# A change to a kernel

A Trainium2 kernel in Tile for eight cores. Each change is traced through the code before it is run; then its result is given, and at the end why.

## The inputs

From the reference program:

~~~python
kernel_name = 'mk_prb_d1_jaxref_r8_591e25'
~~~

The reference program's inputs, by name, type and shape, before any split over the cores:

~~~text
L0_attn_x: bfloat16 [8, 256, 128]
L0_attn_WQ: bfloat16 [16, 8, 128]
L0_attn_WK: bfloat16 [16, 8, 128]
L0_attn_WV: bfloat16 [16, 8, 128]
L0_attn_WO: bfloat16 [128, 128]
L0_attn_gamma: bfloat16 [128]
L0_attn_beta: bfloat16 [128]
L0_ffn_expert_tokens: bfloat16 [8, 128]
L0_ffn_W1: bfloat16 [8, 128, 512]
L0_ffn_b1: bfloat16 [8, 512]
L0_ffn_W2: bfloat16 [8, 512, 512]
L0_ffn_b2: bfloat16 [8, 512]
L0_ffn_W3: bfloat16 [8, 512, 128]
L0_ffn_b3: bfloat16 [8, 128]
~~~

## The kernel

This version passes the check below.

~~~python
import ml_dtypes
import numpy as np
from concourse import mybir
BF = mybir.dt.bfloat16
F32 = mybir.dt.float32
I32 = mybir.dt.int32
U32 = mybir.dt.uint32
ALU = mybir.AluOpType
ACTF = mybir.ActivationFunctionType
AX = mybir.AxisListType
ET = mybir.EngineType
CORES = ("core_a", "core_b", "hbm")
GROUP = [list(range(8))]
B = 8
S = 256
D = 128
H = 512
E = 8
NH = 16
DH = 8
CAP = 96
HC = CAP // 2
PAD = 98
ROUNDS = -(-S // CAP)
EPS = 1e-5
MAGIC = 0x5F3759DF
def input_shard_spec():
    return {
        "L0_attn_x": (CORES, None, None),
        "L0_ffn_W1": (CORES, None, None),
        "L0_ffn_b1": (CORES, None),
        "L0_ffn_W2": (CORES, None, None),
        "L0_ffn_b2": (CORES, None),
        "L0_ffn_W3": (CORES, None, None),
    }
def _consts():
    cols, at = [], {}
    def put(name, a):
        a = np.asarray(a, np.float32)
        at[name] = (sum(c.shape[1] for c in cols), a.shape[1])
        cols.append(a)
    p = np.arange(128)
    perm = np.zeros((128, 128))
    for m in range(64):
        perm[2 * m + 1, 2 * m] = -1.0
        perm[2 * m, 2 * m + 1] = 1.0
    put("perm", perm)
    blk = p[:, None] // DH == p[None, :] // DH
    put("center", np.eye(128) - blk / DH)
    put("slot", (p[:, None] % 32 // 8 == np.arange(4)[None, :]))
    head = p // DH
    decay = 1.0 - 2.0 ** (-5.0 - head.astype(np.float64))
    put("blockdiag", blk * (decay**128)[:, None])
    freq = 10.0 ** (-4.0 * (np.arange(0, DH, 2) / DH))
    ang = np.arange(S)[None, :] * freq[(p % DH) // 2][:, None]
    local = (np.arange(S) % 128)[None, :]
    up = decay[:, None] ** local
    down = decay[:, None] ** (-local)
    early = sum(c.shape[1] for c in cols)
    put("qcos", np.cos(ang) * up)
    put("qsin", np.sin(ang) * up)
    put("kcos", np.cos(ang) * down)
    put("ksin", np.sin(ang) * down)
    return np.concatenate(cols, 1).astype(ml_dtypes.bfloat16), at, early
def kernel(tc, ins, outs):
    nc = tc.nc
    table, at, early = _consts()
    ctab = nc.inline_tensor(table, name="ctab")
    out = outs[0][:, :, :]
    def flat(t):
        return t[(slice(None),) * len(t.shape)].flatten()
    with (
        tc.sbuf_pool(name="const", bufs=1) as cp,
        tc.sbuf_pool(name="work", bufs=1) as wp,
        tc.psum_pool(name="mm", bufs=3) as pmm,
        tc.psum_pool(name="sm", bufs=3) as psm,
        tc.psum_pool(name="acc", bufs=1) as pacc,
        tc.manual_schedule(engines={ET.PE, ET.Activation, ET.DVE, ET.SP}),
    ):
        def mm(name, shape, dt=F32):
            return pmm.tile(shape, dt, name=name, tag="mm")
        def sm(name, shape, dt=F32):
            return psm.tile(shape, dt, name=name, tag="sm")
        x_nat = cp.tile([128, 2, D], BF, name="x_nat")
        nc.sync.dma_start(x_nat[:], ins["L0_attn_x"][0].rearrange("(p t) d -> p t d", t=2))
        et = cp.tile([8, D], BF, name="et")
        nc.scalar.dma_start(et[:], ins["L0_ffn_expert_tokens"][:, :])
        ct = cp.tile([128, early], BF, name="ct")
        nc.sync.dma_start(ct[:], ctab[:, :early])
        wqkv = cp.tile([128, 3, D], BF, name="wqkv")
        for i, n in enumerate(("WQ", "WK", "WV")):
            nc.sync.dma_start(wqkv[:, i, :], flat(ins["L0_attn_" + n]).rearrange("(p d) -> p d", d=D))
        rotab = cp.tile([128, 4, S], BF, name="rotab")
        nc.sync.dma_start(rotab[:], ctab[:, early:].rearrange("p (i s) -> p i s", i=4))
        w1 = cp.tile([128, H], BF, name="w1")
        nc.sync.dma_start(w1[:], ins["L0_ffn_W1"][0])
        w2 = cp.tile([128, 4, H], BF, name="w2")
        nc.sync.dma_start(w2[:], ins["L0_ffn_W2"][0].rearrange("(k p) h -> p k h", p=128))
        w3 = cp.tile([128, 4, D], BF, name="w3")
        nc.sync.dma_start(w3[:], ins["L0_ffn_W3"][0].rearrange("(k p) d -> p k d", p=128))
        wo = cp.tile([128, D], BF, name="wo")
        nc.sync.dma_start(wo[:], ins["L0_attn_WO"][:, :])
        b3 = cp.tile([8, D], BF, name="b3")
        nc.sync.dma_start(b3[:], ins["L0_ffn_b3"][:, :])
        ones = cp.tile([128, 128], BF, name="ones")
        nc.vector.memset(ones[:], 1.0)
        eps = cp.tile([128, 1], F32, name="eps")
        nc.vector.memset(eps[:], EPS)
        ident = cp.tile([128, 128], BF, name="ident")
        nc.gpsimd.affine_select(
            ident[:], ones[:], pattern=[[-1, 128]], compare_op=ALU.is_equal, fill=0.0, base=0, channel_multiplier=1
        )
        cmat = cp.tile([128, 128], BF, name="cmat")
        nc.vector.tensor_scalar(cmat[:], ident[:], 1.0 / D, None, ALU.subtract)
        upper = cp.tile([128, 128], BF, name="upper")
        nc.gpsimd.affine_select(
            upper[:], ones[:], pattern=[[1, 128]], compare_op=ALU.is_ge, fill=0.0, base=0, channel_multiplier=-1
        )
        iota8 = cp.tile([128, 8], BF, name="iota8")
        nc.gpsimd.iota(iota8[:], [[1, 8]], base=0, channel_multiplier=0, allow_small_or_imprecise_dtypes=True)
        iota = cp.tile([128, CAP, E], BF, name="iota")
        nc.gpsimd.iota(iota[:], [[1, CAP], [0, E]], base=1, channel_multiplier=0, allow_small_or_imprecise_dtypes=True)
        rows = cp.tile([10, 128], BF, name="rows")
        nc.gpsimd.dma_start(rows[0:4, :], flat(ins["L0_ffn_b1"]).rearrange("(r c) -> r c", c=128))
        nc.gpsimd.dma_start(rows[4:8, :], flat(ins["L0_ffn_b2"]).rearrange("(r c) -> r c", c=128))
        nc.gpsimd.dma_start(rows[8:9, :], flat(ins["L0_attn_gamma"]).rearrange("(r c) -> r c", c=128))
        nc.gpsimd.dma_start(rows[9:10, :], flat(ins["L0_attn_beta"]).rearrange("(r c) -> r c", c=128))
        dummy = cp.tile([128, 1], F32, name="dummy")
        nc.scalar.activation(dummy[:], eps[:], ACTF.Sqrt)
        def c(name):
            lo, n = at[name]
            return ct[:, lo : lo + n]
        ps_f = [pacc.tile([128, D], F32, name=f"ps_f{t}") for t in range(2)]
        def warm(n):
            for _ in range(n):
                nc.tensor.matmul(ps_f[0][:], ones[:], ones[:], start=True, stop=True, skip_group_check=True)
        warm(16)
        ps_x = sm("ps_x", [128, 2, 128], BF)
        for t in range(2):
            nc.tensor.transpose(ps_x[:, t, :], x_nat[:, t, :], ident[:])
        ps_e = sm("ps_e", [128, 8], BF)
        nc.tensor.transpose(ps_e[:], et[:], ident[0:8, 0:8])
        xT = wp.tile([128, 2, 128], BF, name="xT")
        nc.scalar.copy(xT[:], ps_x[:])
        st = wp.tile([128, 2, 6], F32, name="st")
        mv = wp.tile([128, 2, 2], F32, name="mv")
        nc.vector.bn_stats(st[:, 0, :], x_nat[:, 0, :])
        eT = wp.tile([128, 8], BF, name="eT")
        nc.vector.tensor_copy(eT[:], ps_e[:])
        warm(3)
        ps_ec = sm("ps_ec", [128, 8])
        nc.tensor.matmul(ps_ec[:], cmat[:], eT[:], start=True, stop=True)
        nc.vector.bn_stats(st[:, 1, :], x_nat[:, 1, :])
        ecT = wp.tile([128, 2, 8], BF, name="ecT")
        nc.vector.tensor_copy(ecT[:, 0, :], ps_ec[:])
        nc.vector.tensor_tensor(ecT[:, 1, :], ps_ec[:], ecT[:, 0, :], ALU.subtract)
        for t in range(2):
            nc.vector.bn_aggr(mv[:, t, :], st[:, t, :])
        std = wp.tile([128, 2], F32, name="std")
        nc.scalar.activation(std[:], mv[:, :, 1], ACTF.Sqrt, bias=eps[:])
        nc.scalar.activation(dummy[:], eps[:], ACTF.Gelu)
        warm(5)
        ps_s = sm("ps_s", [128, 2, 8])
        for i in range(2):
            for t in range(2):
                nc.tensor.matmul(
                    ps_s[:, t, :], xT[:, t, :], ecT[:, i, :], start=(i == 0 and t == 0), stop=(i == 1),
                    skip_group_check=True,
                )
        ps_w = mm("ps_w", [128, 2, 256])
        for i in range(2):
            nc.tensor.matmul(ps_w[:, i, 0:128], wqkv[:, i, :], ident[:], start=True, stop=True)
            nc.tensor.matmul(ps_w[:, i, 128:256], wqkv[:, i, :], c("perm"), start=True, stop=True)
        wT = cp.tile([128, 2, 256], BF, name="wT")
        nc.scalar.copy(wT[:], ps_w[:])
        ps_v = sm("ps_v", [128, 128])
        nc.tensor.matmul(ps_v[:], wqkv[:, 2, :], c("center"), start=True, stop=True)
        wvT = cp.tile([128, 128], BF, name="wvT")
        nc.scalar.copy(wvT[:], ps_v[:])
        mx = wp.tile([128, 2, 8], F32, name="mx")
        ix = wp.tile([128, 2, 8], U32, name="ix")
        for t in range(2):
            nc.vector.max(mx[:, t, :], ps_s[:, t, :])
        for t in range(2):
            nc.vector.max_index(ix[:, t, :], mx[:, t, :], ps_s[:, t, :])
        eq = wp.tile([128, 2, 2, 8], BF, name="eq")
        nc.vector.tensor_tensor(
            eq[:],
            iota8[:].unsqueeze(1).unsqueeze(1).to_broadcast([128, 2, 2, 8]),
            ix[:, :, 0:2].unsqueeze(3).to_broadcast([128, 2, 2, 8]),
            ALU.is_equal,
        )
        rstd = wp.tile([128, 2], F32, name="rstd")
        nc.vector.reciprocal(rstd[:], std[:])
        mask = wp.tile([128, 2, 8], BF, name="mask")
        nc.vector.tensor_tensor(mask[:], eq[:, :, 0, :], eq[:, :, 1, :], ALU.add)
        nmr = wp.tile([128, 2], F32, name="nmr")
        nc.vector.scalar_tensor_tensor(nmr[:], mv[:, :, 0], -1.0, rstd[:], ALU.mult, ALU.mult)
        xn = wp.tile([128, 2, D], BF, name="xn")
        for t in range(2):
            nc.scalar.activation(
                xn[:, t, :], x_nat[:, t, :], ACTF.Identity, scale=rstd[:, t : t + 1], bias=nmr[:, t : t + 1]
            )
        warm(3)
        ps_p = sm("ps_p", [128, 2, 8])
        for i in range(2):
            nc.tensor.matmul(
                ps_p[:, 0:2, :], upper[:], eq[:, :, i, :], start=(i == 0), stop=False, skip_group_check=True
            )
        for i in range(2):
            nc.tensor.matmul(
                ps_p[:, 1, :], ones[:], eq[:, 0, i, :], start=False, stop=(i == 1), skip_group_check=True
            )
        val = wp.tile([128, 2, 8], BF, name="val")
        nc.vector.tensor_tensor(val[:], ps_p[:, 0:2, :], mask[:], ALU.mult)
        ps_m = sm("ps_m", [128, 8])
        nc.tensor.matmul(ps_m[:], ones[:], mask[:, 0, :], start=True, stop=False)
        nc.tensor.matmul(ps_m[:], ones[:], mask[:, 1, :], start=False, stop=True)
        warm(4)
        ps_n = sm("ps_n", [128, 2, 128], BF)
        for t in range(2):
            nc.tensor.transpose(ps_n[:, t, :], xn[:, t, :], ident[:])
        xnT = wp.tile([128, S], BF, name="xnT")
        nc.scalar.copy(xnT[:].rearrange("d (p t) -> d t p", t=2), ps_n[:])
        send = {}
        def one_hot(r, vals):
            P = wp.tile([128, 2, CAP, E], BF, name=f"P{r}", tag="P" + "x" * bool(r))
            for t in range(2):
                nc.vector.tensor_tensor(
                    P[:, t, :, :], iota[:], vals[:, t, :].unsqueeze(1).to_broadcast([128, CAP, E]), ALU.is_equal
                )
            return P
        def compact(r, P):
            ps_g = [mm(f"ps_g{r}{h}", [128, HC, E]) for h in range(2)]
            for t in range(2):
                for h in range(2):
                    nc.tensor.matmul(
                        ps_g[h][:], xn[:, t, :], P[:, t, h * HC : (h + 1) * HC, :], start=(t == 0), stop=(t == 1)
                    )
            sd = send[r]
            nc.vector.tensor_copy(sd[:, :, 0:HC].rearrange("p e c -> p c e"), ps_g[0][:])
            nc.scalar.copy(sd[:, :, HC:CAP].rearrange("p e c -> p c e"), ps_g[1][:])
        def dispatch(r):
            recv = wp.tile([128, B, PAD], BF, name=f"recv{r}", tag="recv" + "x" * bool(r))
            with tc.collective(replica_groups=GROUP, shared_outs=[recv[:]], sems=1) as cc:
                n = cc.remote_dma_broadcast_einops(
                    recv[:], send[r][:], remote_sem=cc.sems[0], rearrange="R p S f -> S p R f"
                )
                cc.wait_inc(cc.sems[0], n, acquire=[recv[:]])
            return recv
        P = one_hot(0, val)
        send[0] = wp.tile([128, E, PAD], BF, name="send0")
        nc.gpsimd.memset(send[0][:, :, CAP + 1], 0.0)
        nc.vector.reduce_max(send[0][:, :, CAP], ps_m[:].unsqueeze(1).to_broadcast([128, 8, 8]), axis=AX.X)
        compact(0, P)
        recv = dispatch(0)
        ps_q = mm("ps_q", [128, 2, S])
        for j in range(2):
            nc.tensor.matmul(ps_q[:, j, :], wT[:, 0, j * 128 : j * 128 + 128], xnT[:], start=True, stop=True)
        ps_kk = sm("ps_kk", [128, 2, S])
        for j in range(2):
            nc.tensor.matmul(ps_kk[:, j, :], wT[:, 1, j * 128 : j * 128 + 128], xnT[:], start=True, stop=True)
        ps_vv = sm("ps_vv", [128, 2, 128])
        for t in range(2):
            nc.tensor.matmul(ps_vv[:, t, :], xnT[:, t * 128 : t * 128 + 128], wvT[:], start=True, stop=True)
        ps_r = sm("ps_r", [128, 10], BF)
        nc.tensor.transpose(ps_r[:], rows[:], ident[0:10, 0:10])
        v = wp.tile([128, 2, 128], BF, name="v")
        nc.scalar.copy(v[:], ps_vv[:])
        bcol = cp.tile([128, 10], F32, name="bcol")
        nc.scalar.copy(bcol[:], ps_r[:])
        slot32 = cp.tile([128, 4], F32, name="slot32")
        nc.scalar.copy(slot32[:], c("slot"))
        mT = wp.tile([8, 2, 128], BF, name="mT")
        ps_mt = sm("ps_mt", [8, 2, 128], BF)
        for t in range(2):
            nc.tensor.transpose(ps_mt[:, t, :], mask[:, t, :], ident[:])
        nc.scalar.activation(mT[:], ps_mt[:], ACTF.Copy, scale=0.5)
        warm(16)
        for t in range(2):
            nc.tensor.matmul(ps_f[t][:], ident[:], x_nat[:, t, :], start=True, stop=False, skip_group_check=True)
            nc.tensor.matmul(ps_f[t][:], mT[:, t, :], b3[:], start=False, stop=False, skip_group_check=True)
        prod, rot = {}, {}
        for i, ps in enumerate((ps_q, ps_kk)):
            prod[i] = wp.tile([128, 2, S], BF, name=f"prod{i}")
            nc.vector.tensor_tensor(prod[i][:], ps[:], rotab[:, 2 * i : 2 * i + 2, :], ALU.mult)
        for i in range(2):
            rot[i] = wp.tile([128, S], BF, name=f"rot{i}")
        qT, kT = rot[0], rot[1]
        qm = wp.tile([128, 4, S], BF, name="qm")
        nc.vector.tensor_tensor(qT[:], prod[0][:, 0, :], prod[0][:, 1, :], ALU.add)
        nc.vector.tensor_scalar(qm[:, 0, :], qT[:], slot32[:, 0:1], None, ALU.mult)
        for i in range(2, 4):
            nc.scalar.activation(qm[:, i, :], qT[:], ACTF.Copy, scale=slot32[:, i : i + 1])
        nc.vector.tensor_tensor(kT[:], prod[1][:, 0, :], prod[1][:, 1, :], ALU.add)
        nc.vector.tensor_scalar(qm[:, 1, :], qT[:], slot32[:, 1:2], None, ALU.mult)
        PTs = {}
        def transposed(r, P, evac):
            PT = wp.tile([CAP, E, 2, 128], BF, name=f"PT{r}", tag="PT" + "x" * bool(r))
            for q in range(4):
                pt = mm(f"pt{r}{q}", [CAP, 2, 2, 128], BF)
                for e in range(2):
                    for t in range(2):
                        nc.tensor.transpose(pt[:, e, t, :], P[:, t, :, 2 * q + e], ident[:])
                evac[q](PT[:, 2 * q : 2 * q + 2, :, :], pt[:])
            PTs[r] = PT
        vcopy, acopy = nc.vector.tensor_copy, nc.scalar.copy
        A = wp.tile([128, 2, NH, 128], BF, name="A")
        def scores(t, g):
            ps = sm(f"ps_a{t}{g}", [128, 4, 128])
            nc.tensor.matmul(
                ps[:], kT[32 * g : 32 * g + 32, t * 128 : t * 128 + 128],
                qm[32 * g : 32 * g + 32, :, t * 128 : t * 128 + 128], start=True, stop=True,
            )
            nc.vector.tensor_tensor(
                A[:, t, 4 * g : 4 * g + 4, :], ps[:], upper[:].unsqueeze(1).to_broadcast([128, 4, 128]), ALU.mult
            )
        ktok = wp.tile([128, 128], BF, name="ktok")
        state = wp.tile([128, 128], BF, name="state")
        def state_of_first(step):
            if step == 0:
                ps_k = sm("ps_k", [128, 128], BF)
                nc.tensor.transpose(ps_k[:], kT[:, 0:128], ident[:])
                nc.vector.tensor_copy(ktok[:], ps_k[:])
            else:
                ps_st = sm("ps_st", [128, 128])
                nc.tensor.matmul(ps_st[:], ktok[:], v[:, 0, :], start=True, stop=True)
                nc.vector.tensor_tensor(state[:], ps_st[:], c("blockdiag"), ALU.mult)
        def mlp(r, between=lambda key: None):
            rv = recvs[r]
            x_ = "x" * bool(r)
            h1 = wp.tile([128, 4, 2, 4 * CAP], BF, name=f"h1_{r}", tag="h1" + x_)
            h2 = wp.tile([128, 4, 2, 4 * CAP], BF, name=f"h2_{r}", tag="h2" + x_)
            y = wp.tile([CAP, B, D], BF, name=f"y{r}", tag="y" + x_)
            for h in range(2):
                for m in range(4):
                    ps = mm(f"ps1_{r}{h}{m}", [128, 4 * CAP])
                    nc.tensor.matmul(
                        ps[:], w1[:, m * 128 : m * 128 + 128], rv[:, 4 * h : 4 * h + 4, :CAP], start=True, stop=True
                    )
                    nc.scalar.activation(h1[:, m, h, :], ps[:], ACTF.Gelu, bias=bcol[:, m : m + 1])
                    between((1, h, m))
            for h in range(2):
                for m in range(4):
                    ps = mm(f"ps2_{r}{h}{m}", [128, 4 * CAP])
                    for k in range(4):
                        nc.tensor.matmul(
                            ps[:], w2[:, k, m * 128 : m * 128 + 128], h1[:, k, h, :], start=(k == 0), stop=(k == 3)
                        )
                    nc.scalar.activation(h2[:, m, h, :], ps[:], ACTF.Gelu, bias=bcol[:, 4 + m : 5 + m])
                    between((2, h, m))
            for i, (lo, hi) in enumerate(((0, 4), (4, 6), (6, 8))):
                ps = mm(f"ps3_{r}{i}", [CAP, hi - lo, D])
                for b in range(lo, hi):
                    for k in range(4):
                        nc.tensor.matmul(
                            ps[:, b - lo, :], h2[:, k, b // 4, b % 4 * CAP : (b % 4 + 1) * CAP], w3[:, k, :],
                            start=(k == 0), stop=(k == 3),
                        )
                if i < 2:
                    nc.vector.tensor_scalar(y[:, lo:hi, :], ps[:], 0.5, None, ALU.mult)
                else:
                    nc.scalar.activation(y[:, lo:hi, :], ps[:], ACTF.Copy, scale=0.5)
                between((3, i, 0))
            return y
        def send_back(r, y):
            yr = wp.tile([CAP, E, D], BF, name=f"yr{r}", tag="yr" + "x" * bool(r))
            with tc.collective(replica_groups=GROUP, shared_outs=[yr[:]], sems=1) as cc:
                n = cc.remote_dma_broadcast_einops(
                    yr[:], y[:], remote_sem=cc.sems[0], rearrange="R p S f -> S p R f"
                )
                cc.wait_inc(cc.sems[0], n, acquire=[yr[:]])
            return yr
        recvs = {0: recv}
        def combine(r, yr, last):
            for t in range(2):
                for e in range(E):
                    nc.tensor.matmul(
                        ps_f[t][:], PTs[r][:, e, t, :], yr[:, e, :], start=False,
                        stop=(last and e == E - 1), skip_group_check=True,
                    )
        rn = wp.tile([128, 2, 128], BF, name="rn")
        ps_R = {}
        ss = wp.tile([128, 2, NH], F32, name="ss")
        def retain(t):
            ps = ps_R[t] = sm(f"ps_R{t}", [128, 128])
            if t:
                nc.tensor.matmul(ps[:], qT[:, 128:256], state[:], start=True, stop=False)
            for h in range(NH):
                nc.tensor.matmul(
                    ps[:, 8 * h : 8 * h + 8], A[:, t, h, :], v[:, t, 8 * h : 8 * h + 8],
                    start=(t == 0 and h == 0), stop=(h == NH - 1),
                )
            sq = wp.tile([128, 128], F32, name=f"sq{t}")
            nc.scalar.activation(sq[:], ps[:], ACTF.Square)
            nc.vector.reduce_sum(ss[:, t, :], sq[:].rearrange("p (h u) -> p h u", u=DH), axis=AX.X)
        def normalise():
            ve = wp.tile([128, 2, NH], F32, name="ve")
            nc.vector.tensor_scalar(ve[:], ss[:], 1.0 / DH, EPS, ALU.mult, ALU.add)
            sh = wp.tile([128, 2, NH], I32, name="sh")
            nc.vector.tensor_scalar(sh[:], ve[:].bitcast(I32), 1, None, ALU.logical_shift_right)
            g = wp.tile([128, 2, NH], I32, name="g0")
            nc.vector.tensor_scalar(g[:], sh[:], -1.0, float(MAGIC), ALU.mult, ALU.add)
            cur = g[:].bitcast(F32)
            for i in range(2):
                a = wp.tile([128, 2, NH], F32, name=f"na{i}")
                nc.vector.tensor_tensor(a[:], cur, cur, ALU.mult)
                b = wp.tile([128, 2, NH], F32, name=f"nb{i}")
                nc.vector.scalar_tensor_tensor(b[:], a[:], -0.5, ve[:], ALU.mult, ALU.mult)
                d = wp.tile([128, 2, NH], F32, name=f"nd{i}")
                nc.vector.scalar_tensor_tensor(d[:], b[:], 1.5, cur, ALU.add, ALU.mult)
                cur = d[:]
            for t in range(2):
                nc.vector.tensor_tensor(
                    rn[:, t, :].rearrange("p (h u) -> p h u", u=DH),
                    ps_R[t][:].rearrange("p (h u) -> p h u", u=DH),
                    cur[:, t, :].unsqueeze(2).to_broadcast([128, NH, DH]), ALU.mult,
                )
        rT = wp.tile([128, S], BF, name="rT")
        def turn():
            ps_rt = sm("ps_rt", [128, 2, 128], BF)
            for t in range(2):
                nc.tensor.transpose(ps_rt[:, t, :], rn[:, t, :], ident[:])
            nc.vector.tensor_scalar(
                rT[:], ps_rt[:].rearrange("p t c -> p (t c)"), bcol[:, 8:9], bcol[:, 9:10], ALU.mult, ALU.add
            )
        def project():
            for t in range(2):
                nc.tensor.matmul(ps_f[t][:], rT[:, t : S : 2], wo[:], start=False, stop=False, skip_group_check=True)
        flagi = wp.tile([1, 1], I32, name="flagi")
        nc.vector.reduce_max(flagi[:], recv[0:1, :, CAP], axis=AX.X)
        def between(key):
            steps = {
                (1, 0, 0): lambda: state_of_first(0),
                (1, 0, 2): lambda: (scores(0, 0), state_of_first(1), scores(0, 1)),
                (1, 0, 3): lambda: scores(0, 2),
                (1, 1, 0): lambda: scores(0, 3),
                (1, 1, 2): lambda: scores(1, 0),
                (1, 1, 3): lambda: scores(1, 1),
                (2, 0, 0): lambda: scores(1, 2),
                (2, 0, 1): lambda: scores(1, 3),
                (2, 0, 3): lambda: retain(0),
                (2, 1, 1): lambda: (retain(1), normalise()),
                (3, 0, 0): turn,
                (3, 2, 0): project,
            }
            steps.get(key, lambda: None)()
        y = mlp(0, between)
        transposed(0, P, [vcopy, acopy, vcopy, acopy])
        combine(0, send_back(0, y), True)
        fin = wp.tile([128, 2, D], BF, name="fin")
        allf = wp.tile([128, B, 2 * D], BF, name="allf")
        def finish():
            nc.vector.tensor_copy(fin[:, 0, :], ps_f[0][:])
            nc.scalar.copy(fin[:, 1, :], ps_f[1][:])
            with tc.collective(replica_groups=GROUP, shared_outs=[allf[:]], sems=1) as cc:
                n = cc.remote_dma_broadcast_einops(
                    allf[:], fin[:].rearrange("p t d -> p (t d)"), remote_sem=cc.sems[0], repeat="R p f -> S p R f"
                )
                cc.wait_inc(cc.sems[0], n, acquire=[allf[:]])
            nc.sync.dma_start(out.rearrange("b (p t) d -> p b (t d)", t=2), allf[:])
        finish()
        most_rv = nc.values_load(flagi[0:1, 0:1], min_val=0, max_val=S)
        with tc.If(most_rv > CAP):
            for r in range(1, ROUNDS):
                vr = wp.tile([128, 2, 8], BF, name=f"val{r}", tag="valr")
                nc.vector.tensor_scalar(vr[:], val[:], float(-CAP * r), None, ALU.add)
                Pr = one_hot(r, vr)
                send[r] = wp.tile([128, E, PAD], BF, name=f"send{r}", tag="sendx")
                compact(r, Pr)
                nc.vector.memset(send[r][:, :, CAP:PAD], 0.0)
                recvs[r] = dispatch(r)
                transposed(r, Pr, [vcopy, acopy, vcopy, acopy])
                combine(r, send_back(r, mlp(r)), r == ROUNDS - 1)
            finish()
~~~

## The check

Each version is built for the chip and then run in the instruction-level simulator with its race detector on. The run must end, and the outputs must be finite and agree with the reference within bounds. A version can fail by a data race, a semaphore race, a deadlock, NaN or inf, wrong values, a read of memory that it has not written, or a refusal by the build. The simulator fills memory that was never written with NaN and refuses most reads of bytes that still belong to an earlier tile. Tile gives a tile its slot at its first write; tiles of one tag take their slots in the order in which the code first writes them, while other ready work may be reordered; a deadlock over slots is found when the kernel is built.

## Change 1, to the kernel above

~~~diff
--- before.py
+++ after.py
@@ -20,6 +20,7 @@
 DH = 8
 CAP = 96
 HC = CAP // 2
+NG = CAP // 16
 PAD = 98
 ROUNDS = -(-S // CAP)
 EPS = 1e-5
@@ -74,17 +75,18 @@
         tc.sbuf_pool(name="work", bufs=1) as wp,
         tc.psum_pool(name="mm", bufs=3) as pmm,
         tc.psum_pool(name="sm", bufs=3) as psm,
-        tc.psum_pool(name="acc", bufs=1) as pacc,
-        tc.manual_schedule(engines={ET.PE, ET.Activation, ET.DVE, ET.SP}),
+        tc.psum_pool(name="acc0", bufs=1) as pacc0,
+        tc.psum_pool(name="acc1", bufs=1) as pacc1,
+        tc.manual_schedule(engines={ET.PE, ET.Activation, ET.DVE, ET.SP, ET.Pool}),
     ):
         def mm(name, shape, dt=F32):
             return pmm.tile(shape, dt, name=name, tag="mm")
         def sm(name, shape, dt=F32):
             return psm.tile(shape, dt, name=name, tag="sm")
+        et = cp.tile([8, D], BF, name="et")
+        nc.sync.dma_start(et[:], ins["L0_ffn_expert_tokens"][:, :])
         x_nat = cp.tile([128, 2, D], BF, name="x_nat")
-        nc.sync.dma_start(x_nat[:], ins["L0_attn_x"][0].rearrange("(p t) d -> p t d", t=2))
-        et = cp.tile([8, D], BF, name="et")
-        nc.scalar.dma_start(et[:], ins["L0_ffn_expert_tokens"][:, :])
+        nc.scalar.dma_start(x_nat[:], ins["L0_attn_x"][0].rearrange("(p t) d -> p t d", t=2))
         ct = cp.tile([128, early], BF, name="ct")
         nc.sync.dma_start(ct[:], ctab[:, :early])
         wqkv = cp.tile([128, 3, D], BF, name="wqkv")
@@ -121,52 +123,67 @@
         iota = cp.tile([128, CAP, E], BF, name="iota")
         nc.gpsimd.iota(iota[:], [[1, CAP], [0, E]], base=1, channel_multiplier=0, allow_small_or_imprecise_dtypes=True)
         rows = cp.tile([10, 128], BF, name="rows")
+        dummy = cp.tile([128, 1], F32, name="dummy")
+        nc.scalar.activation(dummy[:], eps[:], ACTF.Gelu)
+        def c(name):
+            lo, n = at[name]
+            return ct[:, lo : lo + n]
+        ps_f = [pacc0.tile([128, D], F32, name="ps_f0"), None]
+        def warm(n):
+            for _ in range(n):
+                nc.tensor.matmul(ps_f[0][:], ones[:], ones[:], start=True, stop=True, skip_group_check=True)
+        def rsqrt(eng, name, var, scale, shape):
+            def new(n, dt=F32):
+                return wp.tile(shape, dt, name=f"{name}_{n}")
+            ve, g = new("ve"), new("g", I32)
+            eng.tensor_scalar(ve[:], var, scale, EPS, ALU.mult, ALU.add)
+            eng.tensor_scalar(g[:], ve[:].bitcast(I32), -0.5, float(MAGIC), ALU.mult, ALU.add)
+            cur = g[:].bitcast(F32)
+            for i in range(2):
+                a, b, d = new(f"a{i}"), new(f"b{i}"), new(f"d{i}")
+                eng.tensor_tensor(a[:], cur, cur, ALU.mult)
+                eng.tensor_tensor(b[:], a[:], ve[:], ALU.mult)
+                eng.tensor_scalar(b[:], b[:], -0.5, 1.5, ALU.mult, ALU.add)
+                eng.tensor_tensor(d[:], b[:], cur, ALU.mult)
+                cur = d[:]
+            return cur
+        warm(15)
+        ps_e = sm("ps_e", [128, 8], BF)
+        nc.tensor.transpose(ps_e[:], et[:], ident[0:8, 0:8])
+        ps_x = sm("ps_x", [128, 2, 128], BF)
+        for t in range(2):
+            nc.tensor.transpose(ps_x[:, t, :], x_nat[:, t, :], ident[:])
+        xT = wp.tile([128, 2, 128], BF, name="xT")
+        nc.scalar.copy(xT[:], ps_x[:])
+        st = wp.tile([128, 2, 6], F32, name="st")
+        mv = wp.tile([128, 2, 2], F32, name="mv")
+        eT = wp.tile([128, 8], BF, name="eT")
+        nc.vector.tensor_copy(eT[:], ps_e[:])
+        nc.vector.bn_stats(st[:, 0, :], x_nat[:, 0, :])
+        ps_ec = sm("ps_ec", [128, 8])
+        nc.tensor.matmul(ps_ec[:], cmat[:], eT[:], start=True, stop=True)
+        ecT = wp.tile([128, 2, 8], BF, name="ecT")
+        nc.vector.tensor_copy(ecT[:, 0, :], ps_ec[:])
+        nc.vector.tensor_tensor(ecT[:, 1, :], ps_ec[:], ecT[:, 0, :], ALU.subtract)
+        nc.vector.bn_stats(st[:, 1, :], x_nat[:, 1, :])
+        for t in range(2):
+            nc.vector.bn_aggr(mv[:, t, :], st[:, t, :])
+        rstd = rsqrt(nc.gpsimd, "rstd", mv[:, :, 1], 1.0, [128, 2])
+        nmr = wp.tile([128, 2], F32, name="nmr")
+        nc.gpsimd.tensor_tensor(nmr[:], mv[:, :, 0], rstd, ALU.mult)
+        nc.gpsimd.tensor_scalar(nmr[:], nmr[:], -1.0, None, ALU.mult)
+        warm(3)
+        ps_s = sm("ps_s", [128, 2, 8])
+        for i in range(2):
+            for t in range(2):
+                nc.tensor.matmul(
+                    ps_s[:, t, :], xT[:, t, :], ecT[:, i, :], start=(i == 0 and t == 0), stop=(i == 1),
+                    skip_group_check=True,
+                )
         nc.gpsimd.dma_start(rows[0:4, :], flat(ins["L0_ffn_b1"]).rearrange("(r c) -> r c", c=128))
         nc.gpsimd.dma_start(rows[4:8, :], flat(ins["L0_ffn_b2"]).rearrange("(r c) -> r c", c=128))
         nc.gpsimd.dma_start(rows[8:9, :], flat(ins["L0_attn_gamma"]).rearrange("(r c) -> r c", c=128))
         nc.gpsimd.dma_start(rows[9:10, :], flat(ins["L0_attn_beta"]).rearrange("(r c) -> r c", c=128))
-        dummy = cp.tile([128, 1], F32, name="dummy")
-        nc.scalar.activation(dummy[:], eps[:], ACTF.Sqrt)
-        def c(name):
-            lo, n = at[name]
-            return ct[:, lo : lo + n]
-        ps_f = [pacc.tile([128, D], F32, name=f"ps_f{t}") for t in range(2)]
-        def warm(n):
-            for _ in range(n):
-                nc.tensor.matmul(ps_f[0][:], ones[:], ones[:], start=True, stop=True, skip_group_check=True)
-        warm(16)
-        ps_x = sm("ps_x", [128, 2, 128], BF)
-        for t in range(2):
-            nc.tensor.transpose(ps_x[:, t, :], x_nat[:, t, :], ident[:])
-        ps_e = sm("ps_e", [128, 8], BF)
-        nc.tensor.transpose(ps_e[:], et[:], ident[0:8, 0:8])
-        xT = wp.tile([128, 2, 128], BF, name="xT")
-        nc.scalar.copy(xT[:], ps_x[:])
-        st = wp.tile([128, 2, 6], F32, name="st")
-        mv = wp.tile([128, 2, 2], F32, name="mv")
-        nc.vector.bn_stats(st[:, 0, :], x_nat[:, 0, :])
-        eT = wp.tile([128, 8], BF, name="eT")
-        nc.vector.tensor_copy(eT[:], ps_e[:])
-        warm(3)
-        ps_ec = sm("ps_ec", [128, 8])
-        nc.tensor.matmul(ps_ec[:], cmat[:], eT[:], start=True, stop=True)
-        nc.vector.bn_stats(st[:, 1, :], x_nat[:, 1, :])
-        ecT = wp.tile([128, 2, 8], BF, name="ecT")
-        nc.vector.tensor_copy(ecT[:, 0, :], ps_ec[:])
-        nc.vector.tensor_tensor(ecT[:, 1, :], ps_ec[:], ecT[:, 0, :], ALU.subtract)
-        for t in range(2):
-            nc.vector.bn_aggr(mv[:, t, :], st[:, t, :])
-        std = wp.tile([128, 2], F32, name="std")
-        nc.scalar.activation(std[:], mv[:, :, 1], ACTF.Sqrt, bias=eps[:])
-        nc.scalar.activation(dummy[:], eps[:], ACTF.Gelu)
-        warm(5)
-        ps_s = sm("ps_s", [128, 2, 8])
-        for i in range(2):
-            for t in range(2):
-                nc.tensor.matmul(
-                    ps_s[:, t, :], xT[:, t, :], ecT[:, i, :], start=(i == 0 and t == 0), stop=(i == 1),
-                    skip_group_check=True,
-                )
         ps_w = mm("ps_w", [128, 2, 256])
         for i in range(2):
             nc.tensor.matmul(ps_w[:, i, 0:128], wqkv[:, i, :], ident[:], start=True, stop=True)
@@ -177,6 +194,8 @@
         nc.tensor.matmul(ps_v[:], wqkv[:, 2, :], c("center"), start=True, stop=True)
         wvT = cp.tile([128, 128], BF, name="wvT")
         nc.scalar.copy(wvT[:], ps_v[:])
+        slot32 = cp.tile([128, 4], F32, name="slot32")
+        nc.gpsimd.tensor_copy(slot32[:], c("slot"))
         mx = wp.tile([128, 2, 8], F32, name="mx")
         ix = wp.tile([128, 2, 8], U32, name="ix")
         for t in range(2):
@@ -190,12 +209,8 @@
             ix[:, :, 0:2].unsqueeze(3).to_broadcast([128, 2, 2, 8]),
             ALU.is_equal,
         )
-        rstd = wp.tile([128, 2], F32, name="rstd")
-        nc.vector.reciprocal(rstd[:], std[:])
         mask = wp.tile([128, 2, 8], BF, name="mask")
         nc.vector.tensor_tensor(mask[:], eq[:, :, 0, :], eq[:, :, 1, :], ALU.add)
-        nmr = wp.tile([128, 2], F32, name="nmr")
-        nc.vector.scalar_tensor_tensor(nmr[:], mv[:, :, 0], -1.0, rstd[:], ALU.mult, ALU.mult)
         xn = wp.tile([128, 2, D], BF, name="xn")
         for t in range(2):
             nc.scalar.activation(
@@ -248,6 +263,17 @@
                 )
                 cc.wait_inc(cc.sems[0], n, acquire=[recv[:]])
             return recv
+        PTs = {}
+        def transposed(r, P, i, evac):
+            if r not in PTs:
+                PTs[r] = wp.tile([128, NG, 2, 128], BF, name=f"PT{r}", tag="PT" + "x" * bool(r))
+            pt = pacc1.tile([128, 2, 2, 128], BF, name=f"pt{r}{i}", tag="acc1") if r == 0 else mm(f"pt{r}{i}", [128, 2, 2, 128], BF)
+            for j in range(2):
+                for t in range(2):
+                    nc.tensor.transpose(
+                        pt[:, j, t, :], P[:, t, (i + j) * 16 : (i + j + 1) * 16, :].rearrange("p c e -> p e c"), ident[:]
+                    )
+            evac(PTs[r][:, i : i + 2, :, :], pt[:])
         P = one_hot(0, val)
         send[0] = wp.tile([128, E, PAD], BF, name="send0")
         nc.gpsimd.memset(send[0][:, :, CAP + 1], 0.0)
@@ -260,51 +286,41 @@
         ps_kk = sm("ps_kk", [128, 2, S])
         for j in range(2):
             nc.tensor.matmul(ps_kk[:, j, :], wT[:, 1, j * 128 : j * 128 + 128], xnT[:], start=True, stop=True)
+        kraw = wp.tile([128, 2, S], BF, name="kraw")
+        nc.scalar.copy(kraw[:], ps_kk[:])
         ps_vv = sm("ps_vv", [128, 2, 128])
         for t in range(2):
             nc.tensor.matmul(ps_vv[:, t, :], xnT[:, t * 128 : t * 128 + 128], wvT[:], start=True, stop=True)
+        v = wp.tile([128, 2, 128], BF, name="v")
+        nc.scalar.copy(v[:], ps_vv[:])
         ps_r = sm("ps_r", [128, 10], BF)
         nc.tensor.transpose(ps_r[:], rows[:], ident[0:10, 0:10])
-        v = wp.tile([128, 2, 128], BF, name="v")
-        nc.scalar.copy(v[:], ps_vv[:])
         bcol = cp.tile([128, 10], F32, name="bcol")
         nc.scalar.copy(bcol[:], ps_r[:])
-        slot32 = cp.tile([128, 4], F32, name="slot32")
-        nc.scalar.copy(slot32[:], c("slot"))
         mT = wp.tile([8, 2, 128], BF, name="mT")
         ps_mt = sm("ps_mt", [8, 2, 128], BF)
         for t in range(2):
             nc.tensor.transpose(ps_mt[:, t, :], mask[:, t, :], ident[:])
         nc.scalar.activation(mT[:], ps_mt[:], ACTF.Copy, scale=0.5)
-        warm(16)
-        for t in range(2):
+        warm(6)
+        def residual(t):
+            if t == 1:
+                ps_f[1] = pacc1.tile([128, D], F32, name="ps_f1", tag="acc1")
             nc.tensor.matmul(ps_f[t][:], ident[:], x_nat[:, t, :], start=True, stop=False, skip_group_check=True)
             nc.tensor.matmul(ps_f[t][:], mT[:, t, :], b3[:], start=False, stop=False, skip_group_check=True)
         prod, rot = {}, {}
-        for i, ps in enumerate((ps_q, ps_kk)):
+        for i, src in enumerate((ps_q, kraw)):
             prod[i] = wp.tile([128, 2, S], BF, name=f"prod{i}")
-            nc.vector.tensor_tensor(prod[i][:], ps[:], rotab[:, 2 * i : 2 * i + 2, :], ALU.mult)
+            nc.vector.tensor_tensor(prod[i][:], src[:], rotab[:, 2 * i : 2 * i + 2, :], ALU.mult)
         for i in range(2):
             rot[i] = wp.tile([128, S], BF, name=f"rot{i}")
         qT, kT = rot[0], rot[1]
         qm = wp.tile([128, 4, S], BF, name="qm")
         nc.vector.tensor_tensor(qT[:], prod[0][:, 0, :], prod[0][:, 1, :], ALU.add)
-        nc.vector.tensor_scalar(qm[:, 0, :], qT[:], slot32[:, 0:1], None, ALU.mult)
-        for i in range(2, 4):
-            nc.scalar.activation(qm[:, i, :], qT[:], ACTF.Copy, scale=slot32[:, i : i + 1])
         nc.vector.tensor_tensor(kT[:], prod[1][:, 0, :], prod[1][:, 1, :], ALU.add)
-        nc.vector.tensor_scalar(qm[:, 1, :], qT[:], slot32[:, 1:2], None, ALU.mult)
-        PTs = {}
-        def transposed(r, P, evac):
-            PT = wp.tile([CAP, E, 2, 128], BF, name=f"PT{r}", tag="PT" + "x" * bool(r))
-            for q in range(4):
-                pt = mm(f"pt{r}{q}", [CAP, 2, 2, 128], BF)
-                for e in range(2):
-                    for t in range(2):
-                        nc.tensor.transpose(pt[:, e, t, :], P[:, t, :, 2 * q + e], ident[:])
-                evac[q](PT[:, 2 * q : 2 * q + 2, :, :], pt[:])
-            PTs[r] = PT
-        vcopy, acopy = nc.vector.tensor_copy, nc.scalar.copy
+        nc.scalar.activation(qm[:, 3, :], qT[:], ACTF.Copy, scale=slot32[:, 3:4])
+        for i in range(3):
+            nc.vector.tensor_scalar(qm[:, i, :], qT[:], slot32[:, i : i + 1], None, ALU.mult)
         A = wp.tile([128, 2, NH, 128], BF, name="A")
         def scores(t, g):
             ps = sm(f"ps_a{t}{g}", [128, 4, 128])
@@ -329,55 +345,57 @@
         def mlp(r, between=lambda key: None):
             rv = recvs[r]
             x_ = "x" * bool(r)
-            h1 = wp.tile([128, 4, 2, 4 * CAP], BF, name=f"h1_{r}", tag="h1" + x_)
-            h2 = wp.tile([128, 4, 2, 4 * CAP], BF, name=f"h2_{r}", tag="h2" + x_)
-            y = wp.tile([CAP, B, D], BF, name=f"y{r}", tag="y" + x_)
+            h1 = wp.tile([128, 4, 2, B, HC], BF, name=f"h1_{r}", tag="h1" + x_)
+            h2 = wp.tile([128, 4, 2, B, HC], BF, name=f"h2_{r}", tag="h2" + x_)
+            y = wp.tile([128, NG, D], BF, name=f"y{r}", tag="y" + x_)
             for h in range(2):
                 for m in range(4):
-                    ps = mm(f"ps1_{r}{h}{m}", [128, 4 * CAP])
+                    ps = mm(f"ps1_{r}{h}{m}", [128, B, HC])
                     nc.tensor.matmul(
-                        ps[:], w1[:, m * 128 : m * 128 + 128], rv[:, 4 * h : 4 * h + 4, :CAP], start=True, stop=True
+                        ps[:], w1[:, m * 128 : m * 128 + 128], rv[:, :, h * HC : (h + 1) * HC], start=True, stop=True
                     )
-                    nc.scalar.activation(h1[:, m, h, :], ps[:], ACTF.Gelu, bias=bcol[:, m : m + 1])
+                    nc.scalar.activation(h1[:, m, h, :, :], ps[:], ACTF.Gelu, bias=bcol[:, m : m + 1])
                     between((1, h, m))
             for h in range(2):
                 for m in range(4):
-                    ps = mm(f"ps2_{r}{h}{m}", [128, 4 * CAP])
+                    ps = mm(f"ps2_{r}{h}{m}", [128, B, HC])
                     for k in range(4):
                         nc.tensor.matmul(
-                            ps[:], w2[:, k, m * 128 : m * 128 + 128], h1[:, k, h, :], start=(k == 0), stop=(k == 3)
+                            ps[:], w2[:, k, m * 128 : m * 128 + 128], h1[:, k, h, :, :], start=(k == 0), stop=(k == 3)
                         )
-                    nc.scalar.activation(h2[:, m, h, :], ps[:], ACTF.Gelu, bias=bcol[:, 4 + m : 5 + m])
+                    nc.scalar.activation(h2[:, m, h, :, :], ps[:], ACTF.Gelu, bias=bcol[:, 4 + m : 5 + m])
                     between((2, h, m))
-            for i, (lo, hi) in enumerate(((0, 4), (4, 6), (6, 8))):
-                ps = mm(f"ps3_{r}{i}", [CAP, hi - lo, D])
-                for b in range(lo, hi):
+            for n, (lo, hi) in enumerate(((0, 3), (3, 5), (5, 6))):
+                ps = mm(f"ps3_{r}{n}", [128, hi - lo, D])
+                for i in range(lo, hi):
+                    g = i % 3
                     for k in range(4):
                         nc.tensor.matmul(
-                            ps[:, b - lo, :], h2[:, k, b // 4, b % 4 * CAP : (b % 4 + 1) * CAP], w3[:, k, :],
+                            ps[:, i - lo, :], h2[:, k, i // 3, :, 16 * g : 16 * g + 16], w3[:, k, :],
                             start=(k == 0), stop=(k == 3),
                         )
-                if i < 2:
+                if n < 2:
                     nc.vector.tensor_scalar(y[:, lo:hi, :], ps[:], 0.5, None, ALU.mult)
                 else:
                     nc.scalar.activation(y[:, lo:hi, :], ps[:], ACTF.Copy, scale=0.5)
-                between((3, i, 0))
+                between((3, n, 0))
             return y
         def send_back(r, y):
-            yr = wp.tile([CAP, E, D], BF, name=f"yr{r}", tag="yr" + "x" * bool(r))
+            yr = wp.tile([128, NG * D], BF, name=f"yr{r}", tag="yr" + "x" * bool(r))
             with tc.collective(replica_groups=GROUP, shared_outs=[yr[:]], sems=1) as cc:
                 n = cc.remote_dma_broadcast_einops(
-                    yr[:], y[:], remote_sem=cc.sems[0], rearrange="R p S f -> S p R f"
+                    yr[:], y[:].rearrange("p i d -> p (i d)"), remote_sem=cc.sems[0],
+                    rearrange="R (S c) f -> S (R c) f", sizes={"c": 16},
                 )
                 cc.wait_inc(cc.sems[0], n, acquire=[yr[:]])
             return yr
         recvs = {0: recv}
         def combine(r, yr, last):
             for t in range(2):
-                for e in range(E):
+                for i in range(NG):
                     nc.tensor.matmul(
-                        ps_f[t][:], PTs[r][:, e, t, :], yr[:, e, :], start=False,
-                        stop=(last and e == E - 1), skip_group_check=True,
+                        ps_f[t][:], PTs[r][:, i, t, :], yr[:, i * D : (i + 1) * D], start=False,
+                        stop=(last and i == NG - 1), skip_group_check=True,
                     )
         rn = wp.tile([128, 2, 128], BF, name="rn")
         ps_R = {}
@@ -395,27 +413,17 @@
             nc.scalar.activation(sq[:], ps[:], ACTF.Square)
             nc.vector.reduce_sum(ss[:, t, :], sq[:].rearrange("p (h u) -> p h u", u=DH), axis=AX.X)
         def normalise():
-            ve = wp.tile([128, 2, NH], F32, name="ve")
-            nc.vector.tensor_scalar(ve[:], ss[:], 1.0 / DH, EPS, ALU.mult, ALU.add)
-            sh = wp.tile([128, 2, NH], I32, name="sh")
-            nc.vector.tensor_scalar(sh[:], ve[:].bitcast(I32), 1, None, ALU.logical_shift_right)
-            g = wp.tile([128, 2, NH], I32, name="g0")
-            nc.vector.tensor_scalar(g[:], sh[:], -1.0, float(MAGIC), ALU.mult, ALU.add)
-            cur = g[:].bitcast(F32)
-            for i in range(2):
-                a = wp.tile([128, 2, NH], F32, name=f"na{i}")
-                nc.vector.tensor_tensor(a[:], cur, cur, ALU.mult)
-                b = wp.tile([128, 2, NH], F32, name=f"nb{i}")
-                nc.vector.scalar_tensor_tensor(b[:], a[:], -0.5, ve[:], ALU.mult, ALU.mult)
-                d = wp.tile([128, 2, NH], F32, name=f"nd{i}")
-                nc.vector.scalar_tensor_tensor(d[:], b[:], 1.5, cur, ALU.add, ALU.mult)
-                cur = d[:]
+            cur = rsqrt(nc.gpsimd, "gn", ss[:], 1.0 / DH, [128, 2, NH])
             for t in range(2):
                 nc.vector.tensor_tensor(
                     rn[:, t, :].rearrange("p (h u) -> p h u", u=DH),
                     ps_R[t][:].rearrange("p (h u) -> p h u", u=DH),
                     cur[:, t, :].unsqueeze(2).to_broadcast([128, NH, DH]), ALU.mult,
                 )
+        def warm_up(n):
+            ps = mm("ps_warm", [128, 128])
+            for _ in range(n):
+                nc.tensor.matmul(ps[:], ones[:], ones[:], start=True, stop=True)
         rT = wp.tile([128, S], BF, name="rT")
         def turn():
             ps_rt = sm("ps_rt", [128, 2, 128], BF)
@@ -432,21 +440,23 @@
         def between(key):
             steps = {
                 (1, 0, 0): lambda: state_of_first(0),
-                (1, 0, 2): lambda: (scores(0, 0), state_of_first(1), scores(0, 1)),
-                (1, 0, 3): lambda: scores(0, 2),
-                (1, 1, 0): lambda: scores(0, 3),
-                (1, 1, 2): lambda: scores(1, 0),
-                (1, 1, 3): lambda: scores(1, 1),
-                (2, 0, 0): lambda: scores(1, 2),
-                (2, 0, 1): lambda: scores(1, 3),
-                (2, 0, 3): lambda: retain(0),
+                (1, 0, 2): lambda: scores(0, 0),
+                (1, 0, 3): lambda: (scores(0, 1), state_of_first(1)),
+                (1, 1, 0): lambda: scores(0, 2),
+                (1, 1, 2): lambda: scores(0, 3),
+                (1, 1, 3): lambda: scores(1, 0),
+                (2, 0, 0): lambda: (scores(1, 1), transposed(0, P, 0, nc.scalar.copy)),
+                (2, 0, 1): lambda: scores(1, 2),
+                (2, 0, 2): lambda: (scores(1, 3), transposed(0, P, 2, nc.scalar.copy)),
+                (2, 0, 3): lambda: (retain(0), residual(0)),
+                (2, 1, 0): lambda: transposed(0, P, 4, nc.scalar.copy),
                 (2, 1, 1): lambda: (retain(1), normalise()),
+                (2, 1, 2): lambda: residual(1),
                 (3, 0, 0): turn,
-                (3, 2, 0): project,
+                (3, 2, 0): lambda: (project(), warm_up(16)),
             }
             steps.get(key, lambda: None)()
         y = mlp(0, between)
-        transposed(0, P, [vcopy, acopy, vcopy, acopy])
         combine(0, send_back(0, y), True)
         fin = wp.tile([128, 2, D], BF, name="fin")
         allf = wp.tile([128, B, 2 * D], BF, name="allf")
@@ -470,6 +480,7 @@
                 compact(r, Pr)
                 nc.vector.memset(send[r][:, :, CAP:PAD], 0.0)
                 recvs[r] = dispatch(r)
-                transposed(r, Pr, [vcopy, acopy, vcopy, acopy])
+                for i in range(0, NG, 2):
+                    transposed(r, Pr, i, nc.vector.tensor_copy)
                 combine(r, send_back(r, mlp(r)), r == ROUNDS - 1)
             finish()
~~~

### Trace

1. The diff, hunk by hunk.
- `NG = 6` is added.
- `pacc` becomes `pacc0` and `pacc1`, and `ET.Pool` joins the manual schedule.
- `et` loads on sync and `x_nat` on scalar.
- The Sqrt path is replaced by `rsqrt` on gpsimd. The `rows` DMAs move behind it. `ps_e` now precedes `ps_x` in tag sm.
- `slot32` is written on gpsimd.
- `transposed` now works on 16-slot groups. Its `pt` is in tag `acc1` for round 0 and in mm otherwise.
- `kraw` is an SBUF copy of `ps_kk`. `residual(t)` is deferred, and the `qm` split changes.
- `mlp` uses halves of 48 slots. `y` becomes [128,6,128]. `send_back` moves partition blocks, and `combine` loops over 6 groups.
- `normalise` uses `rsqrt`. `warm_up` is new in tag mm. The `between` table is reordered, and the If body calls `transposed` three times.

2. PSUM space: mm 3 + sm 3 + acc0 1 + acc1 1 = 8 banks. The largest tiles include `ps_w`, 2*256*4 = 2048 bytes, and `ps_a`, 2048 bytes. The ps1 tile is 8*48*4 = 1536 bytes, ps3 at most 3*128*4 = 1536, `pt` 2*2*128*2 = 1024. Each fits one bank.

3. Tag `acc1` has one slot. First writes in code order are pt00 at (2,0,0), pt02 at (2,0,2), pt04 at (2,1,0), and `ps_f1` at (2,1,2). Can PE wait forever for this slot? pt02 needs the scalar copy of pt00. That copy sits on Activation after the Gelu of (2,0,0) and needs only four transposes already issued. pt04 and `ps_f1` repeat the pattern. `ps_f1` is then held to the end; rounds above 0 take `pt` from mm through `if r == 0 else mm(...)`. No cycle appears.

4. Is `ps_f[1]` used while it is None? `residual(1)` assigns it at (2,1,2). `project` is at (3,2,0), with `combine` and `finish` later. `warm` touches only `ps_f[0]`, and its last call `warm(6)` precedes `residual(0)` at (2,0,3), whose `start=True` clears the bank's bits. Each accumulator has its bank alone, so the later start in the other bank does not disturb it, in line with the Trainium skill's PSUM page on zero regions. `ps_f1` also begins with `start=True`.

5. sm, three slots. `ps_R0` is taken at (2,0,3) and `ps_R1` at (2,1,1); both are held until the `rn` writes. All eight score tiles are written by (2,0,2) and read by DVE before. `ps_rt` at (3,0,0) takes the third slot. Retain(0) needs A for t=0: g = 0 at (1,0,2), 1 at (1,0,3), 2 at (1,1,0), 3 at (1,1,2). Retain(1) needs t=1: (1,1,3), (2,0,0), (2,0,1), (2,0,2), plus `state` from (1,0,3). All are earlier.
Earlier sm tiles: `ps_kk` is released by `kraw` on Activation, which stands after the compact copy; that copy needs `ps_g01`, already issued on PE. `ps_m` is released by `reduce_max` on DVE, behind `one_hot`, which needs only `val` and `iota`. Neither waits on later PE work.

6. mm: `ps_q` is read by prod[0] on DVE before `flagi`, so a ps1 tile gets a slot. `ps_warm` is the last mm tile of round 0, written 16 times by PE and read by nobody; each matmul is a full group. Its slot frees on PE completion, and rounds then take `ps_g1`. No stale read arises.

7. Pool order now: affine_selects, iotas, `rstd` chain, rows DMAs, `slot32`, `send[0]` memset, dispatch, gn chain, send_back. Does anything wait on Pool while Pool waits on it? The chain waits for `mv` (DVE, from `x_nat`). `ident` and `upper` precede it. `xn` needs `rstd`, and dispatch comes after it. The gn chain needs `ss`, from DVE after `retain(1)`, which needs recv only through earlier DVE `flagi` and PE ps1; the dispatch precedes. DVE then waits for gn before `rn`, with nothing on DVE behind it that gn needs. Even if a collective's wait sits on Pool, every core sends before it, so the order stays acyclic.

8. GpSimd operands. `mv`, `ss`, `ct` and `nmr` are all SBUF; `ps_R` is read only by `nc.scalar` and `nc.vector`. Consecutive Pool instructions are chained, but each core rereads its own partitions, so the GPSIMD page's stale-byte warning about other cores' partitions does not apply.
Numerics: bits of `ve` as I32, times -0.5, plus MAGIC, is the old shift-and-negate without truncation. fp32 near 2^30 rounds by about 64 units, a relative 1e-5 seed change at most, removed by Newton. `b` is a*ve, then -0.5*b+1.5, times cur: the same iteration. `ve` is at least 1e-5, so no zero.
Tile names in `new`: ve, g, a0, b0, d0, a1, b1, d1 under prefix rstd or gn. Do they share one slot of the bufs=1 pool by a common variable? In the passing version two live tiles, `ps_f0` and `ps_f1`, were made in one comprehension in a bufs=1 pool, so the names separate tags.

9. `rstd` is now an AP, sliced as `rstd[:, t : t + 1]`, with shape [128,1]. Fine. `nmr` = -(mean*rstd), in place on the same engine.

10. MLP indices. h=0 takes recv slots 0..47 and h=1 slots 48..95 of [128,8,98]; columns 96 and 97 stay unread. ps3 for i=0: half 0, g=0, slots 0..15; i=3: half 1, g=0, slots 48..63; i=5: half 1, g=2, slots 80..95. So slot = 16i + c. The stationary operand is [128, 8, 16], 128 columns, so output partition = 16b + c. ps3 offsets: n=0 covers 0,1,2; n=1 3,4; n=2 5. All of `y` is written.

11. send_back. Source rows (S c) with c=16: block S goes to core S, landing at (R c), row 16R + c, with R the expert. PT: input chunk (i+j)*16..+16, order `p e c`, so transposed row = 16e + c. For i=4, j=1 this is slots 80..95, PT index 5. The two agree, and `yr` column i*128 is group i. All 128 rows of `yr` are written by eight senders. The helper's body and its `sizes` argument are not printed, nor is the builder's view of a write to the sender's partition offset.

12. Is the stationary pattern legal? The transpose input has free dims [1,8] and [8,16]. Partition stays dim 0, as the SBUF page requires, with later dims element steps. Whether the transpose builder accepts three dims is not printed. Output is BF16 with even unit-step runs of 128, starting on 4-byte boundaries, so the transpose pairing rule holds.

13. Other items. `kraw` rounds k to bfloat16 once before a product that is itself rounded: small. `qm` slots 0..2 are DVE and 3 Activation, all four written before scores. `slot32` precedes them. `dummy` with Gelu reads `eps` after its memset. In the If, PT1 is written for i=0,2,4, then PT2 reuses `PTx` after combine(1).

14. Weighing: no cycle, stale read or index mismatch was found. The riskiest new access is the remote write to partitions 16R..16R+15 of `yr`, closed by `cc.wait_inc(cc.sems[0], n, acquire=[yr[:]])` and by the matching `p e c` order. The residual risk is a builder refusal of the 3-D transpose input or of the partition-wise send. The forecast is that the check will be met.

Verdict before the run: it passes the check (chance of passing: 77 in 100).

### Result

The version was refused by the build.

~~~text
AssertionError: matmul: the stationary operand (lhsT) lowers to [[1536, 128], [1, 8], [8, 16]], which must be a [K, M] pattern with exactly one free dimension (got 3 dims including the partition dim); slice or rearrange lhsT so its free dims merge (the compiler back end: "RHS AP can only have one free dimension")
~~~

## Trying a fix

The message says that a matmul's stationary operand has partition pattern [1536, 128] and two free dims, [1, 8] and [8, 16]; one is allowed. `P` has rows of 2 * 96 * 8 = 1536 elements, and `.rearrange("p c e -> p e c")` in `transposed` gives 8 experts at step 1 and 16 slots at step 8. These do not merge, so that line set it off. Trace step 12 only left the builder's answer open. The same slip is in ps3: `h2[:, k, i // 3, :, 16 * g : 16 * g + 16]` has free steps 48 and 1, and it is built later. Both operands need 128 merged columns ordered expert or batch, then slot. Storing `P` and `h2` by group supplies this and keeps `PT`, `y` and the (R c) rows of `send_back`; changing the transposed row order would disturb the send.

~~~diff
--- before.py
+++ after.py
@@ -240,20 +240,28 @@
         send = {}
         def one_hot(r, vals):
-            P = wp.tile([128, 2, CAP, E], BF, name=f"P{r}", tag="P" + "x" * bool(r))
+            P = wp.tile([128, 2, NG, 128], BF, name=f"P{r}", tag="P" + "x" * bool(r))
             for t in range(2):
                 nc.vector.tensor_tensor(
-                    P[:, t, :, :], iota[:], vals[:, t, :].unsqueeze(1).to_broadcast([128, CAP, E]), ALU.is_equal
+                    P[:, t, :, :].rearrange("p g (e c) -> p g e c", c=16),
+                    iota[:].rearrange("p (g c) e -> p g e c", c=16),
+                    vals[:, t, :].unsqueeze(1).unsqueeze(3).to_broadcast([128, NG, E, 16]), ALU.is_equal
                 )
             return P
         def compact(r, P):
-            ps_g = [mm(f"ps_g{r}{h}", [128, HC, E]) for h in range(2)]
+            ps_g = [mm(f"ps_g{r}{h}", [128, 3, 128]) for h in range(2)]
             for t in range(2):
                 for h in range(2):
                     nc.tensor.matmul(
-                        ps_g[h][:], xn[:, t, :], P[:, t, h * HC : (h + 1) * HC, :], start=(t == 0), stop=(t == 1)
+                        ps_g[h][:], xn[:, t, :], P[:, t, 3 * h : 3 * h + 3, :], start=(t == 0), stop=(t == 1)
                     )
             sd = send[r]
-            nc.vector.tensor_copy(sd[:, :, 0:HC].rearrange("p e c -> p c e"), ps_g[0][:])
-            nc.scalar.copy(sd[:, :, HC:CAP].rearrange("p e c -> p c e"), ps_g[1][:])
+            nc.vector.tensor_copy(
+                sd[:, :, 0:HC].rearrange("p e (g c) -> p g e c", c=16),
+                ps_g[0][:].rearrange("p g (e c) -> p g e c", c=16),
+            )
+            nc.scalar.copy(
+                sd[:, :, HC:CAP].rearrange("p e (g c) -> p g e c", c=16),
+                ps_g[1][:].rearrange("p g (e c) -> p g e c", c=16),
+            )
         def dispatch(r):
             recv = wp.tile([128, B, PAD], BF, name=f"recv{r}", tag="recv" + "x" * bool(r))
@@ -272,5 +280,5 @@
                 for t in range(2):
                     nc.tensor.transpose(
-                        pt[:, j, t, :], P[:, t, (i + j) * 16 : (i + j + 1) * 16, :].rearrange("p c e -> p e c"), ident[:]
+                        pt[:, j, t, :], P[:, t, i + j, :], ident[:]
                     )
             evac(PTs[r][:, i : i + 2, :, :], pt[:])
@@ -347,5 +355,5 @@
             x_ = "x" * bool(r)
             h1 = wp.tile([128, 4, 2, B, HC], BF, name=f"h1_{r}", tag="h1" + x_)
-            h2 = wp.tile([128, 4, 2, B, HC], BF, name=f"h2_{r}", tag="h2" + x_)
+            h2 = wp.tile([128, 4, NG, 128], BF, name=f"h2_{r}", tag="h2" + x_)
             y = wp.tile([128, NG, D], BF, name=f"y{r}", tag="y" + x_)
             for h in range(2):
@@ -364,13 +372,15 @@
                             ps[:], w2[:, k, m * 128 : m * 128 + 128], h1[:, k, h, :, :], start=(k == 0), stop=(k == 3)
                         )
-                    nc.scalar.activation(h2[:, m, h, :, :], ps[:], ACTF.Gelu, bias=bcol[:, 4 + m : 5 + m])
+                    nc.scalar.activation(
+                        h2[:, m, 3 * h : 3 * h + 3, :].rearrange("p g (b c) -> p b g c", c=16),
+                        ps[:].rearrange("p b (g c) -> p b g c", c=16), ACTF.Gelu, bias=bcol[:, 4 + m : 5 + m],
+                    )
                     between((2, h, m))
             for n, (lo, hi) in enumerate(((0, 3), (3, 5), (5, 6))):
                 ps = mm(f"ps3_{r}{n}", [128, hi - lo, D])
                 for i in range(lo, hi):
-                    g = i % 3
                     for k in range(4):
                         nc.tensor.matmul(
-                            ps[:, i - lo, :], h2[:, k, i // 3, :, 16 * g : 16 * g + 16], w3[:, k, :],
+                            ps[:, i - lo, :], h2[:, k, i, :], w3[:, k, :],
                             start=(k == 0), stop=(k == 3),
                         )
~~~

Both stationary operands become 128 adjacent columns, so the refusal should go. The sizes stay: `P` has 1536 elements a partition, `h2` 3072, and each `ps_g` 384. The permutation moves to vector and scalar operands with three free dims, as one input of `eq` already has. The remaining risks are a refusal of such a pattern and a fault hidden later, chiefly the partition-wise `send_back` or a race around it. They leave the patch more likely to pass than not. Chance of passing: 77 in 100.

The patched version passed the check.

The message and the pass bear out that the stationary operand of `transposed` was at fault, and that the regrouped `P` and `h2` are accepted. That the build would have refused the ps3 operand as well follows from the quoted rule; no run stopped at it; the patched version was not run on a chip. The patch cures the fault for the check and keeps the change whole. In exchange `one_hot` reads `iota` at a step of 8 elements; generating `iota` by group would avoid that. No hunk was tested alone.

## Why change 1 failed

The message gives the rule: a matmul's stationary operand has exactly one free dimension. `nc.tensor.transpose` feeds its data operand as lhsT, so the rule covers transposes too. Before the change these operands kept it: `P[:, t, :, 2 * q + e]` is one free dim of step 8, and `b % 4 * CAP : (b % 4 + 1) * CAP` is one contiguous run of `h2`. The refusal comes at the first `transposed(0, P, 0, nc.scalar.copy)`, reached at (2, 0, 0), before ps3 is built.

On a chip. The build refuses this version, so no program exists and nothing reaches a chip.

The trace in hindsight. Step 12 formed the right question and even the dims "[1,8] and [8,16]", then left it as "Whether the transpose builder accepts three dims is not printed". The partition rule it cited does not settle how many free dims a stationary operand may have. Step 10 passed the ps3 operand with "The stationary operand is [128, 8, 16], 128 columns": it counted columns and did not form the steps 48 and 1, so the second breach was missed. Step 14 named the transpose input and the partition-wise send as residual risk and left out the ps3 operand. The send was not what the build refused, and the patched version passed with it unchanged.

The printed code did show the contrast: every lhsT of the passing kernel has a single free dimension, `rT[:, t : S : 2]` with its step of 2 included, while the moving operand `qm[32 * g : 32 * g + 32, :, t * 128 : t * 128 + 128]` has two. Two new lhsT patterns departing from that deserved more weight. The row and slot arithmetic of steps 10 and 11 recounts correctly.

To carry over. When a change regroups tiles, write out the [step, count] pairs of every new matmul lhsT and every transpose input, and check that the free dims merge into one; a correct column count of 128 is not enough.
